# Start-up schedule of a split-precision outer-product matmul kernel: finer first units, weight pieces loaded in steps, and PE warm-up matmuls

A Trainium2 kernel in raw Bass, reviewed for correctness before it was run.

## The reference

~~~python
import numpy as np
import jax
import jax.numpy as jnp
def _softmax(x, axis=-1):
    return jax.nn.softmax(x, axis=axis)
def _gelu(x):
    return jax.nn.gelu(x, approximate=True)
def _silu(x):
    return jax.nn.silu(x)
def _sigmoid(x):
    return jax.nn.sigmoid(x)
def _layernorm(x, axis=-1, eps=1e-05):
    m = jnp.mean(x, axis=axis, keepdims=True)
    v = jnp.var(x, axis=axis, keepdims=True)
    return (x - m) / jnp.sqrt(v + eps)
def _scatter_add(tgt, idx, src, axis=0):
    return tgt.at[idx].add(src)
def _segment_sum(src, seg, n):
    return jax.ops.segment_sum(src, seg, n)
kernel_name = 'mk_rec_standalone_d1_rec_r8_3a3ae0'
def setup_inputs(seed: int=0):
    np.random.seed(seed)
    _w = jnp.asarray
    def _rec_inputs():
        import jax
        import jax.numpy as jnp
        _rk = jax.random.key(seed)
        r_x0 = -9.80646e-05 + 1.00041 * jax.random.normal(jax.random.fold_in(_rk, 1), (2048, 128), jnp.float32)
        r_x = 0.00222621 + 0.99962 * jax.random.normal(jax.random.fold_in(_rk, 2), (2048, 128), jnp.float32)
        return (r_x0, r_x)
    r_x0, r_x = _rec_inputs()
    def _L0_rec_setup():
        import jax, jax.numpy as jnp
        import numpy as np
        B, FIELD, H_PREV, H_NEXT = (512, 128, 128, 256)
        key = jax.random.key(seed)
        k0, k1, k2, k3 = jax.random.split(key, 4)
        x0 = jax.random.normal(k0, (B, FIELD), dtype=jnp.float32)
        x = jax.random.normal(k1, (B, H_PREV), dtype=jnp.float32)
        fan_in = H_PREV * FIELD
        bound = 1.0 / np.sqrt(fan_in)
        W = jax.random.uniform(k2, (H_NEXT, FIELD, H_PREV), dtype=jnp.float32, minval=-bound, maxval=bound)
        b = jax.random.uniform(k3, (H_NEXT,), dtype=jnp.float32, minval=-bound, maxval=bound)
        return {'x0': x0, 'x': x, 'W': W, 'b': b}
    _L0_rec_all = _L0_rec_setup()
    _L0_rec_in = {k: v for k, v in _L0_rec_all.items() if k in ('W', 'b')}
    del _L0_rec_all
    return {'r_x0': r_x0, 'r_x': r_x, 'L0_rec_W': _L0_rec_in['W'], 'L0_rec_b': _L0_rec_in['b']}
def reference(r_x0, r_x, L0_rec_W, L0_rec_b):
    import jax
    import jax.numpy as jnp
    def _L0_rec_ref(x0, x, W, b):
        import jax, jax.numpy as jnp
        import numpy as np
        B, FIELD, H_PREV, H_NEXT = (512, 128, 128, 256)
        outer = x0[:, :, None] * x[:, None, :]
        out = jnp.einsum('bfp,ofp->bo', outer, W) + b
        return out[:, :, None]
    y = _L0_rec_ref(r_x0, r_x, L0_rec_W, L0_rec_b)
    return y
_drawn_inputs = setup_inputs
def setup_inputs(seed=0):
    import zlib
    import numpy as np
    out = dict(_drawn_inputs(seed))
    spreads = {}
    factors = {'L0_rec_b': 7.738}
    for name, (base, spread) in spreads.items():
        noise = np.random.default_rng([zlib.crc32(name.encode()), seed]).standard_normal(out[name].shape)
        drawn = base * np.exp(spread * noise) if base else spread * noise
        out[name] = jnp.asarray(drawn.astype(out[name].dtype))
    for name, factor in factors.items():
        out[name] = (out[name] * factor).astype(out[name].dtype)
    return out
~~~

## The kernel before

This version passed the check below.

~~~python
import concourse.bass as bass
from concourse import mybir
P = 128
BATCH = 2048
FIELD = 128
H_PREV = 128
H_NEXT = 256
CHUNKS = 8
GROUPS = FIELD * H_PREV // P // CHUNKS
NB = 512
BLOCKS = BATCH // NB
HALVES = H_NEXT // P
PIECE = 4
PIECES = CHUNKS // PIECE
RING = 4
DMA = 16
HALF = BATCH // 2
UNITS = ([(0, 0, NB), (0, NB, HALF)]
         + [(j, 0, HALF) for j in range(1, CHUNKS)]
         + [(j, HALF, BATCH) for j in range(CHUNKS)])
def steps_done(g, j):
    return len(UNITS) + (g - 1) * CHUNKS + j + 1
def splits_ready(g, j):
    return 2 + g * PIECES + j // PIECE
def slot_free(u):
    j, first, last = UNITS[u]
    return u - RING + 1 if j >= RING else 0
def build(nc, x0_rows, x_rows, w_pieces, bias_cols, out_t):
    f32 = mybir.dt.float32
    f32r = mybir.dt.float32r
    ALU = mybir.AluOpType
    ACT = mybir.ActivationFunctionType
    x_rot = nc.alloc_sbuf_tensor("x_rot", [P, CHUNKS, BATCH], f32)
    x0_rot = nc.alloc_sbuf_tensor("x0_rot", [P, 2, BATCH], f32)
    w_raw = nc.alloc_sbuf_tensor("w_raw", [P, PIECES, PIECE, H_NEXT], f32)
    wh = nc.alloc_sbuf_tensor("wh", [P, PIECES, PIECE, H_NEXT], f32r)
    wl = nc.alloc_sbuf_tensor("wl", [P, PIECES, PIECE, H_NEXT], f32r)
    z = nc.alloc_sbuf_tensor("z", [P, RING, BATCH], f32)
    zh = nc.alloc_sbuf_tensor("zh", [P, RING, BATCH], f32r)
    zl = nc.alloc_sbuf_tensor("zl", [P, RING, BATCH], f32r)
    bias = nc.alloc_sbuf_tensor("bias", [P, HALVES], f32)
    out_sb = x_rot[:, 0:HALVES, :]
    acc = nc.alloc_psum_tensor("acc", [P, HALVES, BATCH], f32)
    first_w_loaded = nc.alloc_semaphore("first_w_loaded")
    unit_loaded = [nc.alloc_semaphore(f"unit{u}_loaded") for u in range(len(UNITS))]
    unit_loads = [2 if j == 0 else 1 for j, _, _ in UNITS]
    x0_loaded = [nc.alloc_semaphore(f"x0_slot{s}_loaded") for s in range(2)]
    w_loaded = [nc.alloc_semaphore(f"w_slot{s}_loaded") for s in range(PIECES)]
    bias_loaded = nc.alloc_semaphore("bias_loaded")
    z_ready = nc.alloc_semaphore("z_ready")
    zh_ready = nc.alloc_semaphore("zh_ready")
    zl_ready = nc.alloc_semaphore("zl_ready")
    wh_ready = nc.alloc_semaphore("wh_ready")
    wl_ready = nc.alloc_semaphore("wl_ready")
    chunk_multiplied = nc.alloc_semaphore("chunk_multiplied")
    bank_done = nc.alloc_semaphore("bank_done")
    act_bank_copied = nc.alloc_semaphore("act_bank_copied")
    dve_bank_copied = nc.alloc_semaphore("dve_bank_copied")
    out_stored = nc.alloc_semaphore("out_stored")
    with nc.Block() as block:
        def cols(n):
            return slice(n * NB, (n + 1) * NB)
        banks = [(h, n) for n in range(BLOCKS) for h in range(HALVES)]
        act_banks = range(0, len(banks), 2)
        dve_banks = range(1, len(banks), 2)
        @block.sync
        def _(sync):
            def load_x0(g, slot):
                sync.dma_start(x0_rot[:, slot, :], x0_rows[bass.ds(g * CHUNKS, P), :]).then_inc(
                    x0_loaded[slot], DMA)
            def load_w(g, slot):
                sync.dma_start(w_raw[:, slot], w_pieces[bass.ds(g * PIECES + slot, 1)].rearrange(
                    "a k j o -> k (a j) o")).then_inc(w_loaded[slot], DMA)
            for u, (j, first, last) in enumerate(UNITS):
                if j == 0:
                    sync.dma_start(x0_rot[:, 0, first:last], x0_rows[0:P, first:last]).then_inc(
                        unit_loaded[u], DMA)
                sync.dma_start(x_rot[:, j, first:last], x_rows[j:j + P, first:last]).then_inc(
                    unit_loaded[u], DMA)
                if u == 0:
                    sync.dma_start(w_raw[:, 0, 0:1], w_pieces[0, :, 0:1]).then_inc(first_w_loaded, DMA)
                if u == 1:
                    sync.dma_start(w_raw[:, 0, 1:PIECE], w_pieces[0, :, 1:PIECE]).then_inc(w_loaded[0], DMA)
                if u == 3:
                    load_w(0, 1)
            load_x0(1, 1)
            sync.dma_start(bias[:], bias_cols[:, :]).then_inc(bias_loaded, DMA)
            def load_group(g):
                for slot in range(PIECES):
                    sync.wait_ge(wl_ready, splits_ready(g - 1, slot * PIECE))
                    load_w(g, slot)
            def load_next_x0(g, slot):
                sync.wait_ge(z_ready, steps_done(g - 2, CHUNKS - 1))
                load_x0(g, slot)
            with sync.Fori(1, GROUPS - 1, 2) as g:
                load_group(g)
                load_next_x0(g + 1, 0)
                load_group(g + 1)
                load_next_x0(g + 2, 1)
            load_group(GROUPS - 1)
            for copied, i in enumerate(dve_banks):
                h, n = banks[i]
                sync.wait_ge(dve_bank_copied, copied + 1)
                sync.dma_start(out_t[h, :, cols(n)], out_sb[:, h, cols(n)]).then_inc(out_stored, DMA)
            sync.wait_ge(out_stored, DMA * len(banks))
        @block.scalar
        def _(act):
            def round_w(j0, j1, slot):
                nc.scalar.copy(wh[:, slot, j0:j1], w_raw[:, slot, j0:j1]).then_inc(wh_ready, 1)
            def round_z(g, j):
                act.wait_ge(z_ready, steps_done(g, j))
                act.wait_ge(chunk_multiplied, steps_done(g, j - RING))
                nc.scalar.copy(zh[:, j % RING, :], z[:, j % RING, :]).then_inc(zh_ready, 1)
            def next_wh(g, j):
                slot = (j + 1) // PIECE % PIECES
                act.wait_ge(w_loaded[slot], DMA * (g + 1 + (j + 1) // CHUNKS))
                act.wait_ge(chunk_multiplied, steps_done(g, j - PIECE))
                round_w(0, PIECE, slot)
            def group(g):
                for j in range(CHUNKS):
                    round_z(g, j)
                    if j % PIECE == PIECE - 1:
                        next_wh(g, j)
            for u, (j, first, last) in enumerate(UNITS):
                if u == 0:
                    act.wait_ge(first_w_loaded, DMA)
                    round_w(0, 1, 0)
                act.wait_ge(z_ready, u + 1)
                if slot_free(u):
                    act.wait_ge(chunk_multiplied, slot_free(u))
                nc.scalar.copy(zh[:, j % RING, first:last], z[:, j % RING, first:last]).then_inc(zh_ready, 1)
                if u == 0:
                    act.wait_ge(w_loaded[0], DMA)
                    round_w(1, PIECE, 0)
                if u == PIECE:
                    act.wait_ge(w_loaded[1], DMA)
                    round_w(0, PIECE, 1)
            next_wh(1, -1)
            with act.Fori(1, GROUPS - 1, 2) as g:
                group(g)
                group(g + 1)
            for j in range(CHUNKS):
                round_z(GROUPS - 1, j)
                if j == PIECE - 1:
                    next_wh(GROUPS - 1, j)
            act.wait_ge(bias_loaded, DMA)
            for copied, i in enumerate(act_banks):
                h, n = banks[i]
                act.wait_ge(bank_done, i + 1)
                nc.scalar.activation(out_sb[:, h, cols(n)], acc[:, h, cols(n)], ACT.Identity,
                                     bias=bias[:, h:h + 1]).then_inc(act_bank_copied, 1)
                act.wait_ge(act_bank_copied, copied + 1)
                act.dma_start(out_t[h, :, cols(n)], out_sb[:, h, cols(n)]).then_inc(out_stored, DMA)
        @block.vector
        def _(dve):
            def outer_product(g, j, slot):
                dve.wait_ge(zl_ready, steps_done(g, j - RING))
                nc.vector.tensor_tensor(z[:, j % RING, :], x0_rot[:, slot, :], x_rot[:, j, :],
                                        ALU.mult).then_inc(z_ready, 1)
            def z_rest(g, j):
                dve.wait_ge(zh_ready, steps_done(g, j))
                dve.wait_ge(chunk_multiplied, steps_done(g, j - RING))
                nc.vector.tensor_tensor(zl[:, j % RING, :], z[:, j % RING, :],
                                        zh[:, j % RING, :].bitcast(f32), ALU.subtract).then_inc(zl_ready, 1)
            def unit_product(u):
                j, first, last = UNITS[u]
                dve.wait_ge(unit_loaded[u], DMA * unit_loads[u])
                if slot_free(u):
                    dve.wait_ge(zl_ready, slot_free(u))
                nc.vector.tensor_tensor(z[:, j % RING, first:last], x0_rot[:, 0, first:last],
                                        x_rot[:, j, first:last], ALU.mult).then_inc(z_ready, 1)
            def unit_rest(u):
                j, first, last = UNITS[u]
                dve.wait_ge(zh_ready, u + 1)
                if slot_free(u):
                    dve.wait_ge(chunk_multiplied, slot_free(u))
                nc.vector.tensor_tensor(zl[:, j % RING, first:last], z[:, j % RING, first:last],
                                        zh[:, j % RING, first:last].bitcast(f32),
                                        ALU.subtract).then_inc(zl_ready, 1)
            def w_rest(j0, j1, slot):
                nc.vector.tensor_tensor(wl[:, slot, j0:j1], w_raw[:, slot, j0:j1],
                                        wh[:, slot, j0:j1].bitcast(f32), ALU.subtract).then_inc(wl_ready, 1)
            def next_wl(g, j):
                dve.wait_ge(wh_ready, splits_ready(g, j + 1))
                w_rest(0, PIECE, (j + 1) // PIECE % PIECES)
            def group(g, slot, x0_loads):
                for j in range(CHUNKS):
                    if j < CHUNKS - 1:
                        outer_product(g, j + 1, slot)
                    else:
                        dve.wait_ge(x0_loaded[1 - slot], DMA * x0_loads)
                        outer_product(g + 1, 0, 1 - slot)
                    z_rest(g, j)
                    if j % PIECE == PIECE - 1:
                        next_wl(g, j)
            unit_product(0)
            dve.wait_ge(wh_ready, 1)
            w_rest(0, 1, 0)
            unit_rest(0)
            unit_product(1)
            for u in range(1, len(UNITS)):
                if u < len(UNITS) - 1:
                    unit_product(u + 1)
                else:
                    dve.wait_ge(x0_loaded[1], DMA)
                    outer_product(1, 0, 1)
                unit_rest(u)
                if u == 1:
                    dve.wait_ge(wh_ready, 2)
                    w_rest(1, PIECE, 0)
                if u == PIECE:
                    dve.wait_ge(wh_ready, 3)
                    w_rest(0, PIECE, 1)
            next_wl(0, CHUNKS - 1)
            with dve.Fori(1, GROUPS - 1, 2) as g:
                group(g, 1, (g + 1) // 2)
                group(g + 1, 0, (g + 3) // 2)
            for j in range(CHUNKS):
                if j < CHUNKS - 1:
                    outer_product(GROUPS - 1, j + 1, 1)
                z_rest(GROUPS - 1, j)
                if j == PIECE - 1:
                    next_wl(GROUPS - 1, j)
            dve.wait_ge(bias_loaded, DMA)
            for i in dve_banks:
                h, n = banks[i]
                dve.wait_ge(bank_done, i + 1)
                nc.vector.tensor_scalar(out_sb[:, h, cols(n)], acc[:, h, cols(n)], bias[:, h:h + 1], None,
                                        ALU.add).then_inc(dve_bank_copied, 1)
        @block.tensor
        def _(pe):
            def product(w, zz, j, h, n, start=False, stop=False):
                wj = w[:, j // PIECE, j % PIECE, h * P:(h + 1) * P]
                return nc.tensor.matmul(acc[:, h, cols(n)], wj, zz[:, j % RING, cols(n)],
                                        start=start, stop=stop)
            def passes(j, blocks):
                for h in range(HALVES):
                    for w, part in ((wh, zh), (wh, zl), (wl, zh)):
                        for n in blocks:
                            done = product(w, part, j, h, n)
                done.then_inc(chunk_multiplied, 1)
            def chunk(g, j):
                if j % PIECE == 0:
                    pe.wait_ge(wl_ready, splits_ready(g, j))
                pe.wait_ge(zl_ready, steps_done(g, j))
                passes(j, range(BLOCKS))
            for u, (j, first, last) in enumerate(UNITS):
                blocks = range(first // NB, last // NB)
                if u == 2:
                    pe.wait_ge(wl_ready, 2)
                if u == 1 + PIECE:
                    pe.wait_ge(wl_ready, 3)
                if j > 0:
                    pe.wait_ge(zl_ready, u + 1)
                    passes(j, blocks)
                    continue
                if u == 0:
                    pe.wait_ge(wh_ready, 1)
                pe.wait_ge(zh_ready, u + 1)
                for h in range(HALVES):
                    for n in blocks:
                        product(wh, zh, 0, h, n, start=True)
                if u == 0:
                    pe.wait_ge(wl_ready, 1)
                for h in range(HALVES):
                    for n in blocks:
                        product(wl, zh, 0, h, n)
                pe.wait_ge(zl_ready, u + 1)
                for h in range(HALVES):
                    for n in blocks:
                        done = product(wh, zl, 0, h, n)
                done.then_inc(chunk_multiplied, 1)
            with pe.Fori(1, GROUPS - 1, 2) as g:
                for j in range(CHUNKS):
                    chunk(g, j)
                for j in range(CHUNKS):
                    chunk(g + 1, j)
            for j in range(CHUNKS - 1):
                chunk(GROUPS - 1, j)
            pe.wait_ge(zl_ready, steps_done(GROUPS - 1, CHUNKS - 1))
            for h, n in banks:
                product(wh, zh, CHUNKS - 1, h, n)
                product(wl, zh, CHUNKS - 1, h, n)
                product(wh, zl, CHUNKS - 1, h, n, stop=True).then_inc(bank_done, 1)
def kernel(r_x0, r_x, L0_rec_W, L0_rec_b):
    import numpy as np
    import concourse.bacc as bacc
    from concourse.bass_utils import run_bass_kernel_spmd
    x0_rows = np.ascontiguousarray(np.concatenate([r_x0.T, r_x0.T]))
    x_rows = np.ascontiguousarray(np.concatenate([r_x.T, r_x.T]))
    k = np.arange(P)
    f = (k[None, :] + CHUNKS * np.arange(GROUPS)[:, None]) % FIELD
    p = (k[None, :] + np.arange(CHUNKS)[:, None]) % H_PREV
    w_by_pair = np.ascontiguousarray(np.asarray(L0_rec_W).transpose(1, 2, 0))
    w_diag = w_by_pair[f[:, None, :], p[None, :, :]]
    w_pieces = np.ascontiguousarray(
        w_diag.reshape(GROUPS * PIECES, PIECE, P, H_NEXT).transpose(0, 2, 1, 3))
    bias_cols = np.ascontiguousarray(np.asarray(L0_rec_b).reshape(HALVES, P).T)
    nc = bacc.Bacc("TRN2", target_bir_lowering=False, num_devices=1)
    arrays = {"x0_rows": x0_rows, "x_rows": x_rows, "w_pieces": w_pieces, "bias_cols": bias_cols}
    args = [nc.dram_tensor(name, a.shape, mybir.dt.from_np(a.dtype), kind="ExternalInput").ap()
            for name, a in arrays.items()]
    out = nc.dram_tensor("out_t", (HALVES, P, BATCH), mybir.dt.float32, kind="ExternalOutput").ap()
    build(nc, *args, out)
    result = run_bass_kernel_spmd(nc, [arrays], core_ids=[0]).results[0]["out_t"]
    return np.ascontiguousarray(result.reshape(H_NEXT, BATCH).T)[:, :, None]
~~~

## The change

The change shortens the time before the tensor engine is busy with useful work. The first four chunks now start on 512-column units, and their weights arrive in three DMAs with a semaphore each, so that rounding, splitting and multiplying begin on small pieces. While the first loads are in flight, twelve matmuls on a zeroed bf16 tile keep the PE array active. The semaphore arithmetic of the steady-state loop is restated for 20 units and three first weight steps.

~~~diff
--- before.py
+++ after.py
@@ -14,15 +14,18 @@
 PIECES = CHUNKS // PIECE
 RING = 4
 DMA = 16
 HALF = BATCH // 2
-UNITS = ([(0, 0, NB), (0, NB, HALF)]
-         + [(j, 0, HALF) for j in range(1, CHUNKS)]
+UNITS = ([(j, 0, NB) for j in range(PIECE)]
+         + [(j, NB, HALF) for j in range(PIECE)]
+         + [(j, 0, HALF) for j in range(PIECE, CHUNKS)]
          + [(j, HALF, BATCH) for j in range(CHUNKS)])
+FIRST_STEPS = [(0, 1), (1, 2), (2, PIECE)]
+WARM_UP = 12
 def steps_done(g, j):
     return len(UNITS) + (g - 1) * CHUNKS + j + 1
 def splits_ready(g, j):
-    return 2 + g * PIECES + j // PIECE
+    return len(FIRST_STEPS) + g * PIECES + j // PIECE
 def slot_free(u):
     j, first, last = UNITS[u]
     return u - RING + 1 if j >= RING else 0
 def build(nc, x0_rows, x_rows, w_pieces, bias_cols, out_t):
@@ -39,14 +42,16 @@
     zh = nc.alloc_sbuf_tensor("zh", [P, RING, BATCH], f32r)
     zl = nc.alloc_sbuf_tensor("zl", [P, RING, BATCH], f32r)
     bias = nc.alloc_sbuf_tensor("bias", [P, HALVES], f32)
     out_sb = x_rot[:, 0:HALVES, :]
+    zeros = nc.alloc_sbuf_tensor("zeros", [P, NB], mybir.dt.bfloat16)
     acc = nc.alloc_psum_tensor("acc", [P, HALVES, BATCH], f32)
-    first_w_loaded = nc.alloc_semaphore("first_w_loaded")
+    first_w_loaded = [nc.alloc_semaphore(f"first_w{i}_loaded") for i in range(len(FIRST_STEPS))]
     unit_loaded = [nc.alloc_semaphore(f"unit{u}_loaded") for u in range(len(UNITS))]
     unit_loads = [2 if j == 0 else 1 for j, _, _ in UNITS]
     x0_loaded = [nc.alloc_semaphore(f"x0_slot{s}_loaded") for s in range(2)]
     w_loaded = [nc.alloc_semaphore(f"w_slot{s}_loaded") for s in range(PIECES)]
+    zeros_ready = nc.alloc_semaphore("zeros_ready")
     bias_loaded = nc.alloc_semaphore("bias_loaded")
     z_ready = nc.alloc_semaphore("z_ready")
     zh_ready = nc.alloc_semaphore("zh_ready")
     zl_ready = nc.alloc_semaphore("zl_ready")
@@ -76,13 +81,12 @@
                     sync.dma_start(x0_rot[:, 0, first:last], x0_rows[0:P, first:last]).then_inc(
                         unit_loaded[u], DMA)
                 sync.dma_start(x_rot[:, j, first:last], x_rows[j:j + P, first:last]).then_inc(
                     unit_loaded[u], DMA)
-                if u == 0:
-                    sync.dma_start(w_raw[:, 0, 0:1], w_pieces[0, :, 0:1]).then_inc(first_w_loaded, DMA)
-                if u == 1:
-                    sync.dma_start(w_raw[:, 0, 1:PIECE], w_pieces[0, :, 1:PIECE]).then_inc(w_loaded[0], DMA)
-                if u == 3:
+                if u < len(FIRST_STEPS):
+                    j0, j1 = FIRST_STEPS[u]
+                    sync.dma_start(w_raw[:, 0, j0:j1], w_pieces[0, :, j0:j1]).then_inc(first_w_loaded[u], DMA)
+                if u == PIECE:
                     load_w(0, 1)
             load_x0(1, 1)
             sync.dma_start(bias[:], bias_cols[:, :]).then_inc(bias_loaded, DMA)
             def load_group(g):
@@ -112,31 +116,30 @@
                 act.wait_ge(chunk_multiplied, steps_done(g, j - RING))
                 nc.scalar.copy(zh[:, j % RING, :], z[:, j % RING, :]).then_inc(zh_ready, 1)
             def next_wh(g, j):
                 slot = (j + 1) // PIECE % PIECES
-                act.wait_ge(w_loaded[slot], DMA * (g + 1 + (j + 1) // CHUNKS))
+                act.wait_ge(w_loaded[slot], DMA * (g + 1))
                 act.wait_ge(chunk_multiplied, steps_done(g, j - PIECE))
                 round_w(0, PIECE, slot)
             def group(g):
                 for j in range(CHUNKS):
                     round_z(g, j)
                     if j % PIECE == PIECE - 1:
                         next_wh(g, j)
             for u, (j, first, last) in enumerate(UNITS):
-                if u == 0:
-                    act.wait_ge(first_w_loaded, DMA)
-                    round_w(0, 1, 0)
+                if u < len(FIRST_STEPS):
+                    act.wait_ge(first_w_loaded[u], DMA)
+                    round_w(*FIRST_STEPS[u], 0)
                 act.wait_ge(z_ready, u + 1)
                 if slot_free(u):
                     act.wait_ge(chunk_multiplied, slot_free(u))
                 nc.scalar.copy(zh[:, j % RING, first:last], z[:, j % RING, first:last]).then_inc(zh_ready, 1)
-                if u == 0:
-                    act.wait_ge(w_loaded[0], DMA)
-                    round_w(1, PIECE, 0)
-                if u == PIECE:
+                if u == PIECE + 1:
                     act.wait_ge(w_loaded[1], DMA)
                     round_w(0, PIECE, 1)
-            next_wh(1, -1)
+            act.wait_ge(w_loaded[0], DMA)
+            act.wait_ge(chunk_multiplied, len(UNITS) - PIECE)
+            round_w(0, PIECE, 0)
             with act.Fori(1, GROUPS - 1, 2) as g:
                 group(g)
                 group(g + 1)
             for j in range(CHUNKS):
@@ -152,8 +155,9 @@
                 act.wait_ge(act_bank_copied, copied + 1)
                 act.dma_start(out_t[h, :, cols(n)], out_sb[:, h, cols(n)]).then_inc(out_stored, DMA)
         @block.vector
         def _(dve):
+            nc.vector.memset(zeros[:], 0.0).then_inc(zeros_ready, 1)
             def outer_product(g, j, slot):
                 dve.wait_ge(zl_ready, steps_done(g, j - RING))
                 nc.vector.tensor_tensor(z[:, j % RING, :], x0_rot[:, slot, :], x_rot[:, j, :],
                                         ALU.mult).then_inc(z_ready, 1)
@@ -192,25 +196,26 @@
                         outer_product(g + 1, 0, 1 - slot)
                     z_rest(g, j)
                     if j % PIECE == PIECE - 1:
                         next_wl(g, j)
-            unit_product(0)
-            dve.wait_ge(wh_ready, 1)
-            w_rest(0, 1, 0)
-            unit_rest(0)
-            unit_product(1)
-            for u in range(1, len(UNITS)):
+            for u in range(len(UNITS)):
+                if u == 0:
+                    unit_product(0)
+                if u < len(FIRST_STEPS):
+                    dve.wait_ge(wh_ready, u + 1)
+                    w_rest(*FIRST_STEPS[u], 0)
+                if u == 0:
+                    unit_rest(0)
+                    unit_product(1)
+                    continue
                 if u < len(UNITS) - 1:
                     unit_product(u + 1)
                 else:
                     dve.wait_ge(x0_loaded[1], DMA)
                     outer_product(1, 0, 1)
                 unit_rest(u)
-                if u == 1:
-                    dve.wait_ge(wh_ready, 2)
-                    w_rest(1, PIECE, 0)
-                if u == PIECE:
-                    dve.wait_ge(wh_ready, 3)
+                if u == PIECE + 1:
+                    dve.wait_ge(wh_ready, splits_ready(0, PIECE))
                     w_rest(0, PIECE, 1)
             next_wl(0, CHUNKS - 1)
             with dve.Fori(1, GROUPS - 1, 2) as g:
                 group(g, 1, (g + 1) // 2)
@@ -243,15 +248,19 @@
                 if j % PIECE == 0:
                     pe.wait_ge(wl_ready, splits_ready(g, j))
                 pe.wait_ge(zl_ready, steps_done(g, j))
                 passes(j, range(BLOCKS))
+            pe.wait_ge(zeros_ready, 1)
+            for _ in range(WARM_UP):
+                nc.tensor.matmul(acc[:, HALVES - 1, cols(BLOCKS - 1)], zeros[:, 0:P], zeros[:],
+                                 start=True, stop=True)
             for u, (j, first, last) in enumerate(UNITS):
                 blocks = range(first // NB, last // NB)
-                if u == 2:
-                    pe.wait_ge(wl_ready, 2)
-                if u == 1 + PIECE:
-                    pe.wait_ge(wl_ready, 3)
                 if j > 0:
+                    if u < len(FIRST_STEPS):
+                        pe.wait_ge(wl_ready, u + 1)
+                    if u == 2 * PIECE:
+                        pe.wait_ge(wl_ready, splits_ready(0, PIECE))
                     pe.wait_ge(zl_ready, u + 1)
                     passes(j, blocks)
                     continue
                 if u == 0:
~~~

## The check

The check is the build for the chip, then a run in the instruction-level simulator with its race detector on. The run must end, and the outputs must be finite and agree with the reference within bounds. The ways it can end:

A. it passes
B. a data race: two accesses to the same memory (SBUF, PSUM or DRAM) that nothing orders, a PSUM bank conflict among them
C. a semaphore race: a wait that different increments can meet, or an increment or clear that is not ordered with a wait and can change what the wait sees
D. deadlock or hang: instructions wait on each other for ever, whether the build finds the cycle, the simulator stops, or the run times out
E. NaN or inf turns up in an output or on the way
F. wrong values: finite, but they differ from the reference by more than the check allows
G. a read of memory that was never written or still holds another tile's data, or an access out of bounds
H. the build refuses the kernel: no space, an operand or instruction that the hardware rules do not allow, or a check of the builder such as low-precision accumulation
I. the chip stops the program with an error

## The review, before the run

**Unit list and ring slots.** `UNITS` now has 20 entries: u=0..3 are j=0..3 on columns 0:512, u=4..7 the same j on 512:1024, u=8..11 are j=4..7 on 0:1024, and u=12..19 are j=0..7 on 1024:2048. The risky reuse is u=8, which overwrites slot 0 on columns last used by both u=0 and u=4. `slot_free(8)` is 8-4+1=5, so units 0..4 are finished. u=9 gives 6, which covers u=1 and u=5. u=16 gives 13, which covers u=12. Units with j<4 touch fresh columns, so a wait of 0 is right.

**Handover to group 1.** `steps_done(1, -4)` is 17, which covers u=16, the last user of slot 0; u=8 is earlier. Slots 1 to 3 follow with 18, 19 and 20. z is protected through `zl_ready`, because DVE waited on `zh_ready` first. zh and zl are protected through `chunk_multiplied`, because PE waited on `zl_ready`.

**Weight counters.** `wl_ready` gets three increments from `FIRST_STEPS`, a fourth for slot 1, and a fifth for group 1 slot 0. `splits_ready(0,0)`=3, `(0,4)`=4, `(1,0)`=5 and `(1,4)`=6 all match. `next_wl(0, 7)` waits for `wh_ready` 5, which ACT issues right after its unit loop. `load_group(1)` waits for 3 and then 4 before it overwrites `w_raw`, so both readers have finished.

**`w_loaded`, the place that deserves the least trust.** Slot 0 no longer counts a group-0 load, while slot 1 still does. `next_wh(g, 3)` needs slot 1 loads 0..g, which is 16(g+1). `next_wh(g, 7)` needs slot 0 loads 1..g+1, which is also 16(g+1). The dropped `(j+1)//CHUNKS` term is therefore correct. At the ends, `next_wh(14,7)` waits for 240 from 15 loads, and `next_wh(15,3)` waits for 256 from 16 loads. The replacement for `next_wh(1,-1)` waits for one load and `chunk_multiplied >= 16`. The last group-0 use of weight slot 0 is u=15, so 16 is exact.

**First steps.** PE at u=1 and u=2 waits for `wl_ready` 2 and 3 before it uses pieces 1 and 2. u=3 uses piece 3, which came in step (2,4). u=8 waits for 4 before slot 1. Each first weight DMA has its own semaphore, so completions cannot be confused. DVE reaches `w_raw` through ACT's wait and `wh_ready`.

**Deadlock.** DVE at u=1 needs `wh_ready` 2. ACT issues that after its u=0 copy, which needs only `z_ready` 1. DVE at u=2 needs 3, for which ACT needs `z_ready` 2, already given. At u=5 ACT rounds slot 1 after its own copy, and DVE waits for it after `unit_rest(5)`. `unit_product(u+1)` needs at most `zl_ready` u-2 when u have been issued. The sync engine issues every start-up load before its first wait. No cycle was found.

**Input loads.** x0 columns arrive with u=0, u=4 and u=12, each waiting for 32. DVE has passed those waits before any other unit reads the same columns. `x0_loaded` counts are unchanged. `load_next_x0(2, 0)` waits for `z_ready` 20, which is all units.

**Warm-up and PSUM.** `zeros` is fully written by memset, and PE waits on `zeros_ready`. The matmuls write bank 7 with `start=True, stop=True`, and nothing reads it. u=12 reopens that bank with `start=True`, which overwrites. The Trainium skill's PSUM page says such a matmul clears the bits of its whole bank, and its TensorE page says matmuls complete in program order, so repeated writes by PE from one row tile, as here, are ordered. Each `(h, n)` output is exactly one 2 KiB bank. Each bank gets exactly one real opening, at u=0, u=4 or u=12.

**Space and rules.** SBUF use goes from about 200 KiB to 201 KiB per partition, under the usable 208 KiB. About 39 named semaphores are used. The bf16 128x128 by 128x512 matmul into fp32 is legal.

**Numerics.** The three split products per chunk are unchanged, and only the order of columns at start-up differs.

Chances: A 93%, B 2%, C 1%, D 1%, E 0.5%, F 1%, G 0.5%, H 1%, I 0%.

Forecast: A

## The result

The version passed the check.

## Which parts matter

Each of these was run through the same check:

- the change without its part at lines 208 to 254 (from `if u == 1:`) of the kernel before: failed with a data race ("RaceCondition: Single-core race (core 0) / READ(w_raw) without proper synchronization with prior op WRITE(w_raw) that updates first_w2_loaded to 16, but this READ only waited on first_w2_loaded >= 0. The prior op is SDMA packets on HWDGE queue of SP (qSPDynamicHW) engines 0,1,2,3,4,5,6,7,8,9,10,11,12,13,14,15 (#6 on engine 0). / Prior Instruction I-58 :  SP DMACopy out=[dt.float32@w_raw_set+512:[[2048, 128], [1, 512]]] in=[dt.float32@w_pieces_set+512:[[1024, 128], [1, 512]]] queue=qSPDynamicHW mode=Copy oob_is_err=True cce_op=AluOpType.bypass single_pack")

## Why

The version passed with the race detector on, and one run with a part left out shows one ordering that the start-up depends on.

**First weight pieces.** `FIRST_STEPS` is `[(0, 1), (1, 2), (2, PIECE)]`, so three DMAs fill slot 0 of `w_raw`, each with its own semaphore. ACT waits with `act.wait_ge(first_w_loaded[u], DMA)`, rounds that piece and increments `wh_ready`. DVE never waits on these loads itself. It waits with `dve.wait_ge(wh_ready, u + 1)` and then runs `w_rest(*FIRST_STEPS[u], 0)`. Count 1 covers piece 0, count 2 piece 1, and count 3 pieces 2 and 3, so each read stays within what its count proves.

The run without the change at lines 208 to 254 restores, at `u == 1`, `dve.wait_ge(wh_ready, 2)` followed by `w_rest(1, PIECE, 0)`. That reads pieces 1 to 3, while count 2 proves only pieces 0 and 1. The message names the write at `w_raw_set+512` with 512 elements per partition. At 256 elements per piece, this is pieces 2 and 3. It says the read "only waited on first_w2_loaded >= 0". The message does not print the reading instruction. ACT waits on `first_w_loaded[2]` before its own read of those pieces, and PE does not read `w_raw`, so the restored DVE read is the one that fits.

**Weight counters.** Three first steps, slot 1 of group 0 and slot 0 of group 1 bring `wl_ready` to 5. `splits_ready(1, 0)` is 3 + 2 + 0 = 5. With the old base of 2 it would be 4, a count that slot 1 of group 0 already gives, so PE's wait would no longer prove that the group 1 weights are split (not run).

**`w_loaded[0]`.** Group 0 no longer increments it, so `next_wh` waits for `DMA * (g + 1)`. With the old extra term, the call at g=1, j=7 would ask for 48. Up to that point SP can issue only the slot 0 loads of groups 1 and 2, which give 32. On SP, the slot 0 load of group 3 comes later, behind `wl_ready` 7. DVE gives that seventh increment in `next_wl(1, 7)`, after `wh_ready` 7. ACT gives the seventh `wh_ready` in the `round_w` that follows the wait for 48. ACT would wait for SP, SP for DVE, and DVE for ACT (not run).

**Ring slots.** u=8 rewrites columns 0:1024 of slot 0, last used by u=0 and u=4. `slot_free(8)` is 5, which means units 0 to 4 are done. A value of 4 would leave u=4 open (not run).

**Reuse of weight slot 0.** ACT waits for `chunk_multiplied` to reach `len(UNITS) - PIECE`, which is 16, before it overwrites `wh` for group 1. The last group 0 use of that slot is u=15, the sixteenth unit.

**Warm-up matmuls.** They write one bank of `acc` after `zeros_ready`. All twelve use `start=True`, nothing reads the bank in between, and u=12 opens it again with `start=True`. The Trainium skill's page on PSUM says such a matmul overwrites and clears the status bits of its bank. On a chip, if the u=12 opening lacked `start=True`, it would add to the warm-up result. That result is zero, so a wrong value would not follow from the warm-up alone (not run).

**What stays open.** The part left out also held DVE's new place and wait for the slot 1 split, the warm-up and PE's new waits, so that run says nothing about any of these separately. Its message reports one race, and no run isolates the ring, `w_loaded` or `splits_ready` arithmetic. Those rest on the counts above and on the pass of the whole.

## On a chip

The pass does not show that the twelve zero matmuls raise the PE clock in time; the Trainium skill's page on TensorE describes a free-running activity window of about 3.4 µs, and nothing shown times this kernel. Whether float32r rounding on the chip matches the simulator closely enough for the high and low split is settled by nothing shown.

## The review in hindsight

The review forecast A, and the result was A. The step that decided it was counting each counter again from 20 units and three first steps, above all "Slot 0 no longer counts a group-0 load, while slot 1 still does", which shows why the dropped term is correct.

The run with a part left out bears on another of its steps: "Each first weight DMA has its own semaphore, so completions cannot be confused. DVE reaches `w_raw` through ACT's wait and `wh_ready`." That chain is what broke when the old DVE lines came back.

The place it trusted least, `w_loaded`, was tested by no separate run. The DVE read of `w_raw` was closed in one sentence that did not set the range read against the range each `wh_ready` count covers. The conclusion was still right, and the deadlock paragraph gives the matching counts for u=1 and u=2.

## What to carry to other kernels

When one load is split into several DMAs with a semaphore each, find every reader that is ordered only through another engine's counter. For each of its waits, write down which pieces that count proves and compare them with the slice read. A reader left with a slice wider than its count proves can race even though the engine in between waits correctly, as the run with the change at lines 208 to 254 left out showed.
